# A change to a kernel

A Trainium2 kernel in raw Bass. Each change is traced through the code before it is run; then its result is given, and at the end why.

## The inputs

From the reference program:

~~~python
kernel_name = 'mk_early_fusion_embed_d2_tok_img1024_r4_9e9d65'
~~~

The reference program's inputs, by name, type and shape:

~~~text
x: float32 [32, 3, 128, 128]
x_txt: int32 [32, 128]
L0_tok_W: float32 [768, 256]
L0_tok_b: float32 [256]
L0_txt_weight: float32 [50257, 256]
L0_attn_wq: float32 [256, 256]
L0_attn_wk: float32 [256, 256]
L0_attn_wv: float32 [256, 256]
L0_ffn_w_up: float32 [1024, 256]
L0_ffn_w_down: float32 [256, 1024]
L1_attn_omega: float32 [1, 1, 512]
L1_attn_Win: float32 [1024, 256]
L1_attn_Wl: float32 [512, 512]
L1_attn_bl: float32 [512]
L1_attn_Wv: float32 [512, 512]
L1_attn_bv: float32 [512]
L1_attn_Wout: float32 [256, 512]
L1_ffn_router_indices: int32 [512, 2]
L1_ffn_routing_weights: float32 [512, 8]
L1_ffn_gate_up_proj: float32 [8, 256, 512]
L1_ffn_gate_up_proj_bias: float32 [8, 512]
L1_ffn_down_proj: float32 [8, 256, 256]
L1_ffn_down_proj_bias: float32 [8, 256]
~~~

## The kernel

This version passes the check below. Parts that the changes do not touch are left out, as marked.

~~~python
from contextlib import ExitStack
import concourse.bass as bass
from concourse import mybir
ALU = mybir.AluOpType
ACT = mybir.ActivationFunctionType
F32 = mybir.dt.float32
F32R = mybir.dt.float32r
I32 = mybir.dt.int32
U32 = mybir.dt.uint32
AX_X = mybir.AxisListType.X
P = 128
NB = 32
D = 256
# ... lines 14 to 16 left out
T = N_IMG + N_TXT
# ... lines 18 to 24 left out
DI = 512
IC = DI // P
STEPS = 16
BLOCKS = T // STEPS
BT = STEPS * NB
BTILES = BT // P
# ... lines 31 to 35 left out
MT = 512
LIMIT = 7.0
ALPHA = 1.702
def wait(eng, sem, count):
    if isinstance(count, int) and count <= 0:
        return
    eng.wait_ge(sem, count)
def settle(eng):
    eng.nop(nofuse=True)
class Names:
    pass
def part_a(nc, W, io, consts):
    with ExitStack() as ctx:
        def sb(name, shape, dt=F32):
            return ctx.enter_context(nc.sbuf_tensor(name, shape, dt))
# ... lines 51 to 90 left out
        ps = ctx.enter_context(nc.psum_tensor("psA", [P, 8, 512], F32))
# ... lines 92 to 96 left out
        for name in """tern_in stage_in0 stage_in1 ids_in0 ids_in1 w_hi w_lo w_abs_parts w_abs w_alpha w_alpha_ps w_sum w_sign const_in mask_zero mask_ready
                merge_ps qk_in qk_ready
                patch_in patch_hi patch_lo tok_done emb_img text_in0 text_in1 ln_stats ln_aggr ln_ve ln_rstd ln_out xT_done
                x_hi x_lo t_done t_hi t_lo v_done v_hi v_lo score_done max_done negmax_done exp_done pT_done pT_hi
                pT_lo pv_done rinv_done h1_done ln2_stats ln2_aggr ln2_pair ln2_roots ln2_den ln2_scale ln2_out
                x2T_done x2_hi x2_lo up_done gelu_done sq_done ffn_hi ffn_lo sqsum_done ss_done ms_done rms_done
                rden_done rscale_done down_done h2_done stored""".split():
# ... lines 104 to 107 left out
        for src, hi, lo in ((io["tokW"], tok_h, tok_l), (io["wvT"], wv_h, wv_l), (io["WinT"], W.in_h, W.in_l),
                            (io["WlT"], W.l_h, W.l_l), (io["WvT"], W.v_h, W.v_l), (io["WoutT"], W.out_h, W.out_l)):
# ... lines 110 to 114 left out
        tern = [(io["upT"], 0, flat(up_w)), (io["downT"], 1, flat(dn_w))]
        block = ctx.enter_context(nc.Block())
        def run(eng, step):
            for g in (-2, -1, 0, 1):
                step(g, g % 2, g // 2)
            with eng.Fori(1, G // 2 - 2) as pair_:
                step(2 * pair_, 0, pair_)
                step(2 * pair_ + 1, 1, pair_)
            for g in range(G - 4, G):
                step(g, g % 2, g // 2)
        def has(g, k):
            return not isinstance(g, int) or 0 <= g + k < G
# ... lines 127 to 131 left out
        def _(sp):
            sp.dma_start(bias_tok[:], io["tokb"]).then_inc(s["const_in"], 16)
            sp.dma_start(wq[:], io["wq"]).then_inc(s["qk_in"], 16)
            sp.dma_start(wk[:], io["wk"]).then_inc(s["qk_in"], 16)
            for n, (src, _, _) in enumerate(tern):
                if n:
                    sp.wait_ge(s["w_sum"], 2 * n)
                sp.dma_start(stage[:], src).then_inc(s["tern_in"], 16)
            sp.wait_ge(s["w_sum"], 4)
            for n, (src, _, _, cols) in enumerate(chunks):
                if n >= 2:
                    sp.wait_ge(s["w_lo"], n - 1)
                sp.dma_start(stage_half[n % 2][:, 0:cols], src).then_inc(stage_in[n % 2], 16)
            for k in range(2):
                sp.dma_start(ids[:, k, :], io["ids"][k]).then_inc(ids_in[k], 16)
            def step(g, sl, pr):
                if has(g, 2):
                    wait(sp, s["patch_lo"], g + 2)
                    wait(sp, s["patch_hi"], g + 2)
                    sp.dma_start(patches[:], io["patches"][g + 2]).then_inc(s["patch_in"], 16)
                if has(g, 3) and has(g, 1):
                    sp.wait_ge(text_in[1 - sl], 32 * (pr + 1 + sl))
                    sp.dma_start(ids[:, 1 - sl, :], io["ids"][g + 3]).then_inc(ids_in[1 - sl], 16)
                if has(g, 0):
                    sp.wait_ge(s["h2_done"], g + 1)
                    for j in range(2):
                        sp.dma_start(io["h2"][2 * g + j, 0:N_IMG, :],
                                     h[j * N_IMG:(j + 1) * N_IMG, sl, 0, :]).then_inc(s["stored"], 16)
                        sp.dma_start(io["h2"][2 * g + j, N_IMG:T, :], h[:, sl, 1 + j, :]).then_inc(s["stored"], 16)
            run(sp, step)
            sp.wait_ge(s["stored"], 64 * G)
        @block.gpsimd
        def _(pool):
# ... lines 165 to 177 left out
            def gathers(g, sl, half):
                pool.wait_ge(ids_in[sl], 16 * (half + 1))
                wait(pool, s["h1_done"], g - 1)
                settle(pool)
                for j in range(2):
                    pool.indirect_dma_start(
                        emb[:, sl, 1 + j, :], None, io["table"],
# ... lines 185 to 193 left out
            def step(g, sl, pr):
                def chunk_lo(c):
                    k = FC * g + c
                    pool.wait_ge(s["ffn_hi"], k + 1)
                    nc.gpsimd.tensor_tensor(act_l[:, c, :], act[:, c % 2, :], act_h[:, c, :].bitcast(F32),
                                            ALU.subtract).then_inc(s["ffn_lo"], 1)
# ... lines 200 to 202 left out
                if has(g, 2):
                    pool.wait_ge(s["patch_hi"], g + 3)
                    nc.gpsimd.tensor_tensor(pat_l[:], patches[:], pat_h[:].bitcast(F32),
                                            ALU.subtract).then_inc(s["patch_lo"], 1)
# ... lines 207 to 215 left out
                if has(g, 1):
# ... lines 217 to 222 left out
                    nc.gpsimd.tensor_tensor(roots[:], pair[:], halfpow[:, 0:1, 0:TILES].to_broadcast([P, 2, TILES]),
# ... lines 224 to 227 left out
            run(pool, step)
        @block.scalar
        def _(sc):
# ... lines 231 to 254 left out
            def step(g, sl, pr):
                n = g + 1
                if has(g, 1):
                    hi(xT_h[:], XT[:, :, 0:GT], s["x_hi"], s["xT_done"], s["score_done"], n)
# ... lines 259 to 261 left out
                if has(g, 1):
                    hi(tT_h[:], ps[:, 2:4, 0:GT], s["t_hi"], s["t_done"], s["score_done"], n)
                    hi(v_h[:], VO[:, 0:TILES * D].rearrange("p (a b) -> p a b", a=TILES), s["v_hi"], s["v_done"], s["pv_done"], n)
# ... lines 265 to 267 left out
                if has(g, 1):
                    sc.wait_ge(s["negmax_done"], n + 1)
                    wait(sc, s["rinv_done"], n)
                    for i in range(TILES):
                        last = nc.scalar.activation(prob[:, i, :], prob[:, i, :], ACT.Exp, bias=negmax[:, i:i + 1],
# ... lines 273 to 279 left out
            run(sc, step)
        @block.vector
        def _(v):
            for n, (_, _, out) in enumerate(tern):
# ... lines 284 to 289 left out
                nc.vector.tensor_scalar(half_alpha[:, n:n + 1], ps[:, 7, n:n + 1], 0.5 / (D * FF), None,
                                        ALU.mult).then_inc(s["w_alpha"], 1)
                v.wait_ge(s["w_alpha"], n + 1)
                for half in range(2):
                    col = slice(1024 * half, 1024 * half + 1024)
                    k = 2 * n + half
                    wait(v, s["w_sum"], k)
                    nc.vector.tensor_scalar(tern_tmp[:], stage[:, col], -1.0, half_alpha[:, n:n + 1], ALU.mult,
                                            ALU.is_gt).then_inc(s["w_sign"], 1)
                    v.wait_ge(s["w_sign"], k + 1)
                    last = nc.vector.scalar_tensor_tensor(out=out[:, col], in0=stage[:, col],
                                                          scalar=half_alpha[:, n:n + 1], in1=tern_tmp[:],
                                                          op0=ALU.is_gt, op1=ALU.subtract)
                    last.then_inc(s["w_sum"], 1)
            for n, (_, hi_, lo_, cols) in enumerate(chunks):
                v.wait_ge(s["w_hi"], n + 1)
                nc.vector.tensor_tensor(lo_, stage_half[n % 2][:, 0:cols], hi_.bitcast(F32),
                                        ALU.subtract).then_inc(s["w_lo"], 1)
            v.wait_ge(s["qk_ready"], 1)
            nc.vector.scalar_tensor_tensor(out=qk_l[:], in0=SC[:, 0:DC * D].rearrange("p (a b) -> p a b", a=DC),
                                           scalar=float(D) ** -0.5, in1=qk_h[:].bitcast(F32), op0=ALU.mult,
                                           op1=ALU.subtract).then_inc(s["qk_ready"], 1)
            v.wait_ge(s["const_in"], 16)
            v.wait_ge(s["mask_ready"], 1)
            def lo(out, in_, hi_, got, done, g):
                v.wait_ge(got, g + 1)
                nc.vector.tensor_tensor(out, in_, hi_, ALU.subtract).then_inc(done, 1)
# ... lines 317 to 327 left out
            def step(g, sl, pr):
# ... lines 329 to 346 left out
                if has(g, 1):
# ... lines 348 to 355 left out
                    nc.vector.tensor_scalar(negmax[:], rowmax[:], -1.0, None, ALU.mult).then_inc(s["negmax_done"], 1)
# ... lines 357 to 370 left out
                if has(g, 1):
                    lo(pT_l[:], ps[:, 0:2, :].rearrange("p a b -> p (a b)")[:, 0:5 * P]
                       .rearrange("p (a b) -> p a b", a=5), pT_h[:].bitcast(F32), s["pT_hi"], s["pT_lo"], n)
                    nc.vector.reciprocal(rinv[:], rowsum[:]).then_inc(s["rinv_done"], 1)
                if has(g, 2):
                    v.wait_ge(s["ln_rstd"], m + 1)
                    v.wait_ge(s["ln_aggr"], m + 1)
                    wait(v, s["xT_done"], m)
                    for i in range(TILES):
                        last = nc.vector.tensor_scalar(xn[:, i, :], emb[:, sl, i, :], moments[:, i, 0:1],
                                                       rstd[:, i:i + 1], ALU.subtract, ALU.mult)
                    last.then_inc(s["ln_out"], 1)
                if has(g, 0):
                    v.wait_ge(s["ss_done"], g + 1)
                    nc.vector.tensor_scalar(ms[:], ps[:, 7, D:D + TILES], 1.0 / FF, None, ALU.mult).then_inc(s["ms_done"], 1)
                if has(g, 1):
                    v.wait_ge(s["pv_done"], n + 1)
                    v.wait_ge(s["rinv_done"], n + 1)
                    wait(v, s["stored"], 64 * (n - 1))
                    for i in range(TILES):
                        last = nc.vector.scalar_tensor_tensor(out=h[:, other, i, :], in0=VO[:, i * D:(i + 1) * D],
                                                              scalar=rinv[:, i:i + 1], in1=emb[:, other, i, :],
                                                              op0=ALU.mult, op1=ALU.add)
# ... lines 394 to 403 left out
                if has(g, 0):
# ... lines 405 to 407 left out
                    nc.vector.reciprocal(rscale[:], rden[:]).then_inc(s["rscale_done"], 1)
                if has(g, 1):
                    v.wait_ge(s["ln2_roots"], n + 1)
                    nc.vector.scalar_tensor_tensor(out=den2[:], in0=roots[:, 1, :], scalar=RMS_EPS, in1=roots[:, 0, :],
                                                   op0=ALU.mult, op1=ALU.add).then_inc(s["ln2_den"], 1)
                    v.wait_ge(s["ln2_den"], n + 1)
                    nc.vector.reciprocal(scale2[:], den2[:]).then_inc(s["ln2_scale"], 1)
                    v.wait_ge(s["ln2_scale"], n + 1)
                    wait(v, s["x2T_done"], n)
                    for i in range(TILES):
                        last = nc.vector.tensor_scalar(xn2[:, i, :], h[:, other, i, :], moments2[:, i, 0:1],
                                                       scale2[:, i:i + 1], ALU.subtract, ALU.mult)
                    last.then_inc(s["ln2_out"], 1)
                if has(g, 0):
                    v.wait_ge(s["down_done"], g + 1)
                    v.wait_ge(s["rscale_done"], g + 1)
                    for i in range(TILES):
                        last = nc.vector.scalar_tensor_tensor(out=h[:, sl, i, :],
                                                              in0=ps[:, 6 + i // 2, (i % 2) * D:(i % 2 + 1) * D],
                                                              scalar=rscale[:, i:i + 1], in1=h[:, sl, i, :],
                                                              op0=ALU.mult, op1=ALU.add)
# ... lines 429 to 431 left out
            run(v, step)
        @block.tensor
        def _(pe):
# ... lines 435 to 463 left out
            def down(g, i):
# ... lines 465 to 469 left out
                for c in range(FC):
                    if i == 0:
                        pe.wait_ge(s["ffn_lo"], FC * g + c + 1)
                    for x in (act_h, act_l):
                        last = nc.tensor.matmul(ps[:, 6 + i // 2, (i % 2) * D:(i % 2 + 1) * D],
                                                x[:, c, i * P:(i + 1) * P], dn_w[:, c, :],
                                                start=(c == 0 and x is act_h), stop=(c == FC - 1 and x is act_l))
                return last
            def step(g, sl, pr):
                n, m = g + 1, g + 2
                if has(g, 1):
# ... lines 481 to 485 left out
                    last.then_inc(s["xT_done"], 1)
# ... lines 487 to 489 left out
                if has(g, 1):
# ... lines 491 to 505 left out
                    last.then_inc(s["v_done"], 1)
# ... lines 507 to 533 left out
                if has(g, 1):
                    pe.wait_ge(s["exp_done"], n + 1)
                    pairs = ((0, 0), (1, 0), (1, 1), (2, 0), (2, 1))
                    for k, (i, half) in enumerate(pairs):
                        last = nc.tensor.transpose(ps[:, k // 4, (k % 4) * P:(k % 4 + 1) * P],
                                                   prob[:, i, half * P:(half + 1) * P], ident[:])
# ... lines 540 to 568 left out
            run(pe, step)
def part_b(nc, W, io, consts):
    with ExitStack() as ctx:
        def sb(name, shape, dt=F32):
            return ctx.enter_context(nc.sbuf_tensor(name, shape, dt))
        ident, ones, halfpow = consts.ident, consts.ones, consts.halfpow
        ln_in = sb("B_ln_in", [P, BTILES, D])
        res = sb("B_residual", [P, 2, BTILES, D])
        stats, moments = sb("B_stats", [P, BTILES, 6]), sb("B_moments", [P, BTILES, 2])
        ve, rstd = sb("B_var_eps", [P, BTILES]), sb("B_rstd", [P, BTILES])
        x_h, x_l = sb("B_x_hi", [P, DC, BT], F32R), sb("B_x_lo", [P, DC, BT], F32R)
        xi_h, xi_l = sb("B_xi_hi", [P, IC, BT], F32R), sb("B_xi_lo", [P, IC, BT], F32R)
        drive = sb("B_xi_then_drive", [P, 2, IC, BT])
        lam = sb("B_lam", [P, 2, IC, BT])
        vv_ = sb("B_v", [P, 2, IC, BT])
        refl = sb("B_reflection", [P, 2, IC, BT])
        gate = sb("B_gate", [P, 2, IC, BT])
        tmp = sb("B_tanh", [P, 2, BT])
        vsq = sb("B_v_squared", [P, BT])
        vsum = sb("B_v_squared_sum", [P, BT])
        inv = sb("B_two_over_vv", [P, BT])
        hs = sb("B_states", [P, IC, BT])
        prod, m_, g_, w_ = (sb("B_" + x, [P, IC, NB]) for x in ("prod", "decayed", "driven", "reflected"))
        dots = sb("B_dots", [P, NB])
        ytmp = sb("B_y", [P, IC, P])
# ... lines 594 to 646 stand in the diff
        def rows(t, n, q=None):
            if q is None:
                return t[:, bass.ds(n * STEPS, STEPS), :].rearrange("b (q r) d -> q b r d", q=BTILES)
            return t[:, bass.ds(n * STEPS + 4 * q, 4), :]
# ... lines 651 to 670 stand in the diff
            def piece(kind, k, n, sl, half):
                if kind == "xi":
                    pool.wait_ge(s["xi_hi"], 4 * n + k + 1)
                    nc.gpsimd.tensor_tensor(xi_l[:, k, :], drive[:, sl, k, :], xi_h[:, k, :].bitcast(F32),
                                            ALU.subtract).then_inc(s["xi_lo"], 1)
# ... lines 676 to 691 stand in the diff
                    wait(pool, s["y_lo"], 4 * n + k)
                    nc.gpsimd.tensor_tensor(ytmp[:], gate[:, sl, :, tile(k)], hs[:, :, tile(k)],
                                            ALU.mult).then_inc(s["y_done"], 1)
                if kind == "ysplit":
                    pool.wait_ge(s["y_hi"], 4 * n + k + 1)
                    nc.gpsimd.tensor_tensor(y_l[:, k % 2, :, :], ytmp[:], y_h[:, k % 2, :, :].bitcast(F32),
                                            ALU.subtract).then_inc(s["y_lo"], 1)
                if kind == "ln":
                    pool.wait_ge(s["ln_aggr"], n + 1)
                    settle(pool)
                    nc.gpsimd.tensor_scalar(ve[:], moments[:, :, 1], LN_EPS, None, ALU.add).then_inc(s["ln_ve"], 1)
                    pool.wait_ge(s["ln_ve"], n + 1)
                    wait(pool, s["ln_out"], n)
                    nc.gpsimd.tensor_tensor(rstd[:], ve[:], halfpow[:, 1, 0:BTILES], ALU.pow).then_inc(s["ln_rstd"], 1)
            run(pool, piece)
        @block.scalar
        def _(sc):
            sc.wait_ge(s["c1"], 1)
            nc.scalar.activation(sp_[:, 1, :], sp_[:, 0, :], ACT.Exp, scale=-1.0).then_inc(s["c2"], 1)
            sc.wait_ge(s["c3"], 1)
            nc.scalar.activation(sp_[:, 3, :], sp_[:, 2, :], ACT.Ln).then_inc(s["c4"], 1)
            sc.wait_ge(s["half_ready"], 2)
            def piece(kind, k, n, sl, half):
                if kind == "xi":
                    sc.wait_ge(s["win_done"], 8 * n + k + 1)
                    wait(sc, s["h_done"], 16 * (n - 1))
                    nc.scalar.activation(drive[:, sl, k, :], ps[:, bank(k), :], ACT.Copy).then_inc(s["xi_copy"], 1)
                    wait(sc, s["vproj_done"], 8 * n)
                    nc.scalar.activation(xi_h[:, k, :], ps[:, bank(k), :], ACT.Copy).then_inc(s["xi_hi"], 1)
                if kind == "z":
                    sc.wait_ge(s["win_done"], 8 * n + 4 + k + 1)
                    wait(sc, s["z_gate"], 4 * n + k - 1)
                    if k < 2:
                        wait(sc, s["lam_done"], 4 * n)
                    nc.scalar.activation(tmp[:, k % 2, :], ps[:, bank(4 + k), :], ACT.Tanh,
                                         scale=0.5).then_inc(s["z_tanh"], 1)
                if kind == "l" and k % 2 == 1:
                    m = k // 2
                    sc.wait_ge(s["l_done"], 8 * n + k + 1)
                    if m < 2:
                        sc.wait_ge(s["z_gate"], 4 * n + 3 + m)
                    else:
                        sc.wait_ge(s["lam_done"], 4 * n + m - 1)
                    nc.scalar.activation(tmp[:, m % 2, :], ps[:, bank(8 + m), :], ACT.Tanh, scale=0.5,
                                         bias=vec[:, 1, m:m + 1]).then_inc(s["l_tanh"], 1)
                    sc.wait_ge(s["l_tanh"], 4 * n + m + 1)
                    wait(sc, s["h_done"], 16 * (n - 1))
                    nc.scalar.activation(lam[:, sl, m, :], tmp[:, m % 2, :], ACT.Exp, scale=sp_[:, 7, m:m + 1],
                                         bias=sp_[:, 7, m:m + 1]).then_inc(s["lam_done"], 1)
# ... lines 741 to 748 stand in the diff
                    else:
                        wait(sc, s["vsum_done"], 3 * n + m - 1)
# ... lines 751 to 756 stand in the diff
                    nc.scalar.activation(y_h[:, k % 2, :, :], ytmp[:], ACT.Copy).then_inc(s["y_hi"], 1)
                if kind == "turned":
                    sc.wait_ge(s["xT_done"], n + 1)
                    wait(sc, s["win_done"], 8 * n)
                    nc.scalar.activation(x_h[:], ps[:, 0:2, :], ACT.Copy).then_inc(s["x_hi"], 1)
            run(sc, piece)
        @block.vector
        def _(v):
            v.wait_ge(s["vec_in"], 16)
            omega = vec[:, 0, :]
# ... lines 767 to 773 stand in the diff
            v.wait_ge(s["c3"], 1)
            v.wait_ge(s["c4"], 1)
            nc.vector.tensor_scalar(sp_[:, 4, :], sp_[:, 2, :], -1.0, None, ALU.add).then_inc(s["c5"], 1)
            v.wait_ge(s["c5"], 1)
            nc.vector.tensor_scalar(sp_[:, 5, :], sp_[:, 4, :], 0.0, None, ALU.is_equal).then_inc(s["c5"], 1)
            v.wait_ge(s["c5"], 2)
            nc.vector.tensor_tensor(sp_[:, 4, :], sp_[:, 4, :], sp_[:, 5, :], ALU.add).then_inc(s["c5"], 1)
            nc.vector.tensor_tensor(sp_[:, 3, :], sp_[:, 3, :], sp_[:, 5, :], ALU.add).then_inc(s["c5"], 1)
            v.wait_ge(s["c5"], 4)
            nc.vector.reciprocal(sp_[:, 6, :], sp_[:, 4, :]).then_inc(s["c6"], 1)
            nc.vector.tensor_tensor(sp_[:, 2, :], sp_[:, 1, :], sp_[:, 3, :], ALU.mult).then_inc(s["c6"], 1)
            v.wait_ge(s["c6"], 2)
            nc.vector.tensor_tensor(sp_[:, 0, :], sp_[:, 2, :], sp_[:, 6, :], ALU.mult).then_inc(s["c7"], 1)
            v.wait_ge(s["c7"], 1)
            nc.vector.scalar_tensor_tensor(out=sp_[:, 1, :], in0=omega, scalar=0.0, in1=sp_[:, 0, :], op0=ALU.max,
# ... lines 789 to 795 stand in the diff
            def ahead(n, sl, t):
                prev = col(hs, (t - 1) % STEPS)
# ... lines 798 to 805 stand in the diff
                        gate_piece(k - 1, n, sl)
                if kind == "l" and k == 0:
# ... lines 808 to 831 stand in the diff
                    ahead(n, sl, 0)
                if kind == "scan":
# ... lines 834 to 843 stand in the diff
                                            ALU.mult).then_inc(s["w_done"], 1)
                    v.wait_ge(s["w_done"], 16 * n + k + 1)
                    v.wait_ge(s["driven_done"], 16 * n + k + 1)
                    nc.vector.tensor_tensor(col(hs, k), g_[:], w_[:], ALU.subtract).then_inc(s["h_done"], 1)
                    if k + 1 < STEPS:
                        ahead(n, sl, k + 1)
                if kind == "res":
                    v.wait_ge(s["wout_done"], 4 * n + k + 1)
                    v.wait_ge(res_in[sl], 64 * (half + 1))
                    nc.vector.scalar_tensor_tensor(out=res[:, sl, k, :], in0=ps[:, 6, (k % 2) * D:(k % 2 + 1) * D],
                                                   scalar=0.5, in1=res[:, sl, k, :], op0=ALU.mult,
                                                   op1=ALU.add).then_inc(s["res_done"], 1)
                if kind == "ln":
                    v.wait_ge(s["ln_in"], 64 * (n + 1))
                    for q in range(BTILES):
                        last = nc.vector.bn_stats(stats[:, q, :], ln_in[:, q, :])
# ... lines 860 to 865 left out
                if kind == "apply":
                    v.wait_ge(s["ln_rstd"], n + 1)
                    v.wait_ge(s["ln_aggr"], n + 1)
                    for q in range(BTILES):
                        last = nc.vector.tensor_scalar(ln_in[:, q, :], ln_in[:, q, :], moments[:, q, 0:1],
                                                       rstd[:, q:q + 1], ALU.subtract, ALU.mult)
                    last.then_inc(s["ln_out"], 1)
                if kind == "turned":
                    v.wait_ge(s["x_hi"], n + 1)
                    nc.vector.tensor_tensor(x_l[:], ps[:, 0:2, :], x_h[:].bitcast(F32), ALU.subtract).then_inc(s["x_lo"], 1)
            def gate_piece(k, n, sl):
                v.wait_ge(s["z_tanh"], 4 * n + k + 1)
                wait(v, s["y_done"], 4 * (n - 1))
                nc.vector.scalar_tensor_tensor(out=gate[:, sl, k, :], in0=tmp[:, k % 2, :], scalar=1.0,
                                               in1=ps[:, bank(4 + k), :], op0=ALU.add,
                                               op1=ALU.mult).then_inc(s["z_gate"], 1)
            run(v, piece)
        @block.tensor
        def _(pe):
            def part(out, lh, ll, rh, rl, ks, first_, last_):
                terms = [t for k in ks for t in ((lh(k), rh(k)), (lh(k), rl(k)), (ll(k), rh(k)))]
                for i, (a, b) in enumerate(terms):
                    last = nc.tensor.matmul(out, a, b, start=(first_ and i == 0), stop=(last_ and i == len(terms) - 1))
                return last
            def win(k, j, n):
                return part(ps[:, bank(j), :], lambda c: W.in_h[:, c, j * P:(j + 1) * P],
                            lambda c: W.in_l[:, c, j * P:(j + 1) * P],
                            lambda c: x_h[:, c, :], lambda c: x_l[:, c, :], range(DC), True, True)
            def half_product(wh, wl, j, k):
                m = k // 2
                ks = range(0, IC // 2) if k % 2 == 0 else range(IC // 2, IC)
                return part(ps[:, bank(j), :], lambda c: wh[:, c, m * P:(m + 1) * P], lambda c: wl[:, c, m * P:(m + 1) * P],
                            lambda c: xi_h[:, c, :], lambda c: xi_l[:, c, :], ks, k % 2 == 0, k % 2 == 1)
            def piece(kind, k, n, sl, half):
# ... lines 900 to 906 stand in the diff
                if kind == "z":
                    if k < 3:
                        pe.wait_ge(s["xi_hi"], 4 * n + k + 2)
                    else:
                        pe.wait_ge(s["z_gate"], 4 * n + 1)
                    win(k, 4 + k, n).then_inc(s["win_done"], 1)
                if kind == "l":
                    m = k // 2
                    if k == 0:
                        pe.wait_ge(s["xi_lo"], 4 * n + 4)
                    if k % 2 == 0:
                        if m < 3:
                            pe.wait_ge(s["z_gate"], 4 * n + m + 2)
                        else:
                            pe.wait_ge(s["l_tanh"], 4 * n + 1)
                    half_product(W.l_h, W.l_l, 8 + m, k).then_inc(s["l_done"], 1)
                if kind == "v":
                    m = k // 2
                    if k % 2 == 0:
# ... lines 926 to 932 stand in the diff
                    wait(pe, s["sum_done"], 16 * n + k)
                    nc.tensor.matmul(ps[:, 7, 0:IC * NB], ones[:], prod[:].rearrange("p g b -> p (g b)"), start=True,
# ... lines 935 to 941 stand in the diff
                    wait(pe, s["res_done"], 4 * n + k)
                    part(ps[:, 6, (k % 2) * D:(k % 2 + 1) * D], lambda c: y_h[:, k % 2, c, :],
                         lambda c: y_l[:, k % 2, c, :], lambda c: W.out_h[:, c, :], lambda c: W.out_l[:, c, :],
                         range(IC), True, True).then_inc(s["wout_done"], 1)
                if kind == "turn":
                    pe.wait_ge(s["ln_out"], n + 1)
                    wait(pe, s["x_lo"], n)
                    for q in range(BTILES):
                        for c in range(DC):
                            last = nc.tensor.transpose(ps[:, c, tile(q)], ln_in[:, q, c * P:(c + 1) * P], ident[:])
                    last.then_inc(s["xT_done"], 1)
            run(pe, piece)
def part_c(nc, io, consts):
    MQ = MT // P
    with ExitStack() as ctx:
        def sb(name, shape, dt=F32):
            return ctx.enter_context(nc.sbuf_tensor(name, shape, dt))
# ... lines 959 to 973 left out
        ps = ctx.enter_context(nc.psum_tensor("psC", [P, 8, 512], F32))
        s = {}
        for name in """h_in const_in raw_in0 raw_in1 stats aggr ve rstd normed xT x_hi x_lo cast eq eq_sum wc wcT wcT_copy
                bias bias_added w_hi w_lo gu gate_b up_b up_c tanh glu act a_hi a_lo down acc stored""".split():
            s[name] = ctx.enter_context(nc.semaphore("C_" + name))
        with nc.Block() as clearing:
            @clearing.sync
            def _(sp):
                for sem_ in s.values():
                    sp.sem_clear(sem_)
        raw_in = [s["raw_in0"], s["raw_in1"]]
        rows = io["out"].rearrange("b t d -> (b t) d")[0:MT, :].rearrange("(q p) d -> p q d", p=P)
        block = ctx.enter_context(nc.Block())
        @block.sync
        def _(sp):
            sp.dma_start(acc[:], rows).then_inc(s["h_in"], 16)
            for a, b in ((picked, io["picked"]), (weights, io["routing"]), (b_up, io["up_bias"]), (b_dn, io["down_bias"])):
                sp.dma_start(a[:], b).then_inc(s["const_in"], 16)
            for e in range(E_N):
                if e >= 2:
                    sp.wait_ge(s["w_lo"], e - 1)
                sp.dma_start(raw[:, e % 2, :], io["experts"][e]).then_inc(raw_in[e % 2], 16)
            sp.wait_ge(s["acc"], MQ * E_N)
            sp.dma_start(rows, acc[:]).then_inc(s["stored"], 16)
            sp.wait_ge(s["stored"], 16)
        @block.gpsimd
        def _(pool):
            def split(e):
                pool.wait_ge(s["w_hi"], e + 1)
                nc.gpsimd.tensor_tensor(w_l[:, e % 2, :], raw[:, e % 2, :], w_h[:, e % 2, :].bitcast(F32),
                                        ALU.subtract).then_inc(s["w_lo"], 1)
            split(0)
# ... lines 1006 to 1009 left out
            split(1)
            for e in range(E_N):
                pool.wait_ge(s["a_hi"], e + 1)
                nc.gpsimd.tensor_tensor(a_l[:, e % 2, :, :], glu[:], a_h[:, e % 2, :, :].bitcast(F32),
                                        ALU.subtract).then_inc(s["a_lo"], 1)
                if e + 2 < E_N:
                    split(e + 2)
        @block.scalar
        def _(sc):
            def split(e):
                sc.wait_ge(raw_in[e % 2], 16 * (e // 2 + 1))
                if e >= 2:
                    sc.wait_ge(s["down"], MQ * (e - 1))
                nc.scalar.activation(w_h[:, e % 2, :], raw[:, e % 2, :], ACT.Copy).then_inc(s["w_hi"], 1)
            split(0)
            split(1)
            sc.wait_ge(s["xT"], 1)
            nc.scalar.activation(x_h[:], ps[:, 0:2, :], ACT.Copy).then_inc(s["x_hi"], 1)
            for e in range(E_N):
# ... lines 1029 to 1037 left out
                if e + 2 < E_N:
                    split(e + 2)
        @block.vector
        def _(v):
# ... lines 1042 to 1059 left out
            nc.vector.tensor_tensor(wc[:], wc[:], weights[:], ALU.mult).then_inc(s["wc"], 1)
            v.wait_ge(s["rstd"], 1)
            v.wait_ge(s["aggr"], 1)
            for q in range(MQ):
                last = nc.vector.tensor_scalar(xn[:, q, :], acc[:, q, :], moments[:, q, 0:1], rstd[:, q:q + 1],
                                               ALU.subtract, ALU.mult)
            last.then_inc(s["normed"], 1)
            v.wait_ge(s["x_hi"], 1)
            nc.vector.tensor_tensor(x_l[:], ps[:, 0:2, :], x_h[:].bitcast(F32), ALU.subtract).then_inc(s["x_lo"], 1)
            v.wait_ge(s["wcT"], 1)
            nc.vector.tensor_copy(wcT[:].rearrange("p a b -> p (a b)"), ps[0:E_N, 6, :]).then_inc(s["wcT_copy"], 1)
            v.wait_ge(s["bias"], 1)
# ... lines 1072 to 1075 left out
            def combine(e):
                for q in range(MQ):
                    v.wait_ge(s["down"], MQ * e + q + 1)
                    wait(v, s["acc"], MQ * (e - 1) + q + 1)
                    nc.vector.scalar_tensor_tensor(out=acc[:, q, :], in0=ps[:, (6, 7, 0, 1)[q], 0:D],
                                                   scalar=wc[:, q, e:e + 1], in1=acc[:, q, :], op0=ALU.mult,
                                                   op1=ALU.add).then_inc(s["acc"], 1)
            for e in range(E_N):
# ... lines 1084 to 1101 left out
                for m in range(2):
# ... lines 1103 to 1105 left out
                    nc.vector.scalar_tensor_tensor(out=glu[:, m, :], in0=th[:, m, :], scalar=1.0, in1=gate[:, m, :],
                                                   op0=ALU.add, op1=ALU.mult).then_inc(s["glu"], 1)
                    v.wait_ge(s["glu"], 2 * e + m + 1)
                    v.wait_ge(s["up_c"], 2 * e + m + 1)
                    nc.vector.scalar_tensor_tensor(out=glu[:, m, :], in0=glu[:, m, :], scalar=0.5, in1=up[:, m, :],
                                                   op0=ALU.mult, op1=ALU.mult).then_inc(s["act"], 1)
            combine(E_N - 1)
        @block.tensor
        def _(pe):
# ... lines 1115 to 1133 left out
            last.then_inc(s["bias"], 1)
# ... lines 1135 to 1158 left out
def program(nc, io):
    with ExitStack() as ctx:
        consts, W = Names(), Names()
        def sb(name, shape, dt=F32):
            return ctx.enter_context(nc.sbuf_tensor(name, shape, dt))
# ... lines 1164 to 1166 left out
        W.l_h, W.l_l = sb("Wl_hi", [P, IC, DI], F32R), sb("Wl_lo", [P, IC, DI], F32R)
        W.v_h, W.v_l = sb("Wv_hi", [P, IC, DI], F32R), sb("Wv_lo", [P, IC, DI], F32R)
        W.out_h, W.out_l = sb("Wout_hi", [P, IC, D], F32R), sb("Wout_lo", [P, IC, D], F32R)
# ... lines 1170 to 1183 left out
        part_a(nc, W, io, consts)
        part_b(nc, W, io, consts)
        part_c(nc, io, consts)
def kernel(x, x_txt, L0_tok_W, L0_tok_b, L0_txt_weight, L0_attn_wq, L0_attn_wk, L0_attn_wv, L0_ffn_w_up,
# ... lines 1188 to 1192 left out
    from concourse.bass_utils import run_bass_kernel_spmd as run
    def rows(a):
        a = np.asarray(a)
        c = a.shape[0] // P
        return a.reshape(c, P, -1).transpose(1, 0, 2).reshape(P, -1)
    x = np.asarray(x)
    pat = x.reshape(G, 2, 3, 8, 16, 8, 16).transpose(0, 2, 4, 6, 1, 3, 5).reshape(G, KPC, P, P).transpose(0, 2, 1, 3)
    vectors = np.stack([np.asarray(a).reshape(IC, P).T for a in (L1_attn_omega, L1_attn_bl, L1_attn_bv)], axis=1)
# ... lines 1201 to 1205 left out
    experts = np.concatenate([np.stack([rows(gu[e]) for e in range(E_N)]),
                              np.stack([rows(dn[e]) for e in range(E_N)])], axis=-1)
    arrays = {
        "patches": pat, "ids": np.asarray(x_txt).reshape(G, 2, P).transpose(0, 2, 1),
        "tokW": rows(L0_tok_W), "tokb": np.broadcast_to(np.asarray(L0_tok_b), (P, D)), "table": L0_txt_weight,
        "wq": rows(L0_attn_wq), "wk": rows(L0_attn_wk), "wvT": rows(np.asarray(L0_attn_wv).T),
        "upT": rows(np.asarray(L0_ffn_w_up).T), "downT": rows(np.asarray(L0_ffn_w_down).T),
        "vectors": vectors, "WinT": rows(np.asarray(L1_attn_Win).T), "WlT": rows(np.asarray(L1_attn_Wl).T),
        "WvT": rows(np.asarray(L1_attn_Wv).T), "WoutT": rows(np.asarray(L1_attn_Wout).T),
# ... lines 1215 to 1220 left out
    io, ins = {}, {}
    for name, a in arrays.items():
        a = np.ascontiguousarray(np.asarray(a))
        ins[f"in_{name}"] = a
        io[name] = nc.dram_tensor(f"in_{name}", a.shape, mybir.dt.from_np(a.dtype), kind="ExternalInput").ap()
    io["wq"] = io["wq"].rearrange("p (k n) -> p k n", k=DC)
    io["wk"] = io["wk"].rearrange("p (k n) -> p k n", k=DC)
    io["h2"] = nc.dram_tensor("layer0_out", (NB, T, D), F32, kind="Internal").ap()
    io["out"] = nc.dram_tensor("out_dram", (NB, T, D), F32, kind="ExternalOutput").ap()
    program(nc, io)
    r = run(nc, [ins], core_ids=[0])
    return r.results[0]["out_dram"]
~~~

## The check

Each version is built for the chip and then run in the instruction-level simulator with its race detector on. The run must end, and the outputs must be finite and agree with the reference within bounds. A version can fail by a data race, a semaphore race, a deadlock, NaN or inf, wrong values, a read of memory that it has not written, or a refusal by the build. The simulator fills memory that was never written with NaN and refuses most reads of bytes that still belong to an earlier tile.

## Change 1, to the kernel above

~~~diff
--- before.py
+++ after.py
@@ -594,53 +594,40 @@
         y_h, y_l = sb("B_y_hi", [P, 2, IC, P], F32R), sb("B_y_lo", [P, 2, IC, P], F32R)
         vec = sb("B_channel_vectors", [P, 3, IC])
         sp_ = sb("B_softplus", [P, 8, IC])
-        first = sb("B_past_first", [P, 1])
         ps = ctx.enter_context(nc.psum_tensor("psB", [P, 8, 512], F32))
         s = {}
         for name in """ln_in res_in0 res_in1 ln_stats ln_aggr ln_ve ln_rstd ln_out xT_done x_hi x_lo win_done l_done vproj_done
                 xi_copy xi_hi xi_lo z_tanh z_gate l_tanh lam_done lam_first drive_done v_done vsq_done vsum_done vv_done inv_done
                 lv_done refl_done prod_done decay_done driven_done dot_done sum_done w_done h_done y_done y_hi y_lo
-                wout_done res_done stored vec_in half_ready c1 c2 c3 c4 c5 c6 c7 first_set h_zero""".split():
+                wout_done res_done stored vec_in half_ready c1 c2 c3 c4 c5 c6 c7 h_zero""".split():
             s[name] = ctx.enter_context(nc.semaphore("B_" + name))
         res_in = [s["res_in0"], s["res_in1"]]
         def at(q, r):
             return slice(q * P + r, (q + 1) * P, 4)
         def tile(q):
             return slice(q * P, (q + 1) * P)
-        order = [("xi", 0), ("xi", 1), ("xi", 2), ("xi", 3), ("start", 0)]
-        for m in range(IC):
-            order += [("z", m), ("scan", m)]
-        order += [("y", 0)]
-        extras = {1: [("ysplit", 0)], 2: [("wout", 0), ("drive", 0)], 3: [("y", 1)], 4: [("drive", 1), ("res", 0), ("ln", 0)],
-                  5: [("ysplit", 1)], 6: [("wout", 1), ("drive", 2)], 7: [("y", 2)], 8: [("res", 1), ("drive", 3)],
-                  9: [("ysplit", 2), ("apply", 0)], 10: [("wout", 2)], 11: [("y", 3), ("turn", 0)],
-                  12: [("res", 2), ("vsum", 1)], 13: [("ysplit", 3), ("turned", 0)], 14: [("vsum", 2)],
-                  15: [("vsum", 3), ("wout", 3), ("vv", 0), ("res", 3)]}
-        for i in range(16):
-            order += [("l" if i < 8 else "v", i % 8)]
-            if i < 12:
-                order += [("scan", i + 4)]
-            order += extras.get(i, [])
+        order = """load_ln.0 xi.0 vv.0 xi.1 inv.0 start.0 xi.2 late_wout.3 inv.1 inv.2 inv.3 xi.3 scan.0 late_res.3 load_res.0
+                z.0 scan.1 z.1 scan.2 z.2 scan.3 y.0 z.3 scan.4 l.0 ysplit.0 l.1 scan.5 l.2 scan.6 wout.0
+                l.3 scan.7 y.1 drive.0 res.0 l.4 scan.8 ysplit.1 l.5 drive.1 ln.0 wout.1 l.6 scan.9 l.7 scan.10 drive.2 res.1
+                v.0 scan.11 y.2 v.1 drive.3 apply.0 ysplit.2 v.2 scan.12 wout.2 v.3 turn.0 scan.13 res.2
+                v.4 turned.0 v.5 scan.14 vsum.1 v.6 scan.15 y.3 vsum.2 v.7 ysplit.3 vsum.3""".split()
+        order = [(kind, int(k)) for kind, k in (w.split(".") for w in order)]
         def part_of(kind):
-            return {"xi": 1, "z": 1, "l": 1, "v": 1, "drive": 1, "vsum": 1, "vv": 1,
-                    "ln": 2, "apply": 2, "turn": 2, "turned": 2}.get(kind, 0)
-        def run(eng, piece, begin=None):
+            return {"xi": 1, "z": 1, "l": 1, "v": 1, "drive": 1, "vsum": 1, "load_res": 1, "late_wout": -1, "late_res": -1,
+                    "ln": 2, "apply": 2, "turn": 2, "turned": 2, "load_ln": 2}.get(kind, 0)
+        def run(eng, piece):
             def step(n, sl, half):
-                if begin is not None:
-                    begin(n, sl)
                 for kind, k in order:
                     off = part_of(kind)
                     if not isinstance(n, int) or 0 <= n + off < BLOCKS:
-                        piece(kind, k, n + off, (sl + off) % 2, half + (sl + off) // 2)
+                        piece(kind.removeprefix("late_"), k, n + off, (sl + off) % 2, half + (sl + off) // 2)
             for n in (-2, -1, 0, 1):
                 step(n, n % 2, n // 2)
             with eng.Fori(1, BLOCKS // 2 - 1) as half_:
                 step(2 * half_, 0, half_)
                 step(2 * half_ + 1, 1, half_)
-            for n in (BLOCKS - 2, BLOCKS - 1):
+            for n in (BLOCKS - 2, BLOCKS - 1, BLOCKS):
                 step(n, n % 2, n // 2)
-        def exists(n, k):
-            return not isinstance(n, int) or 0 <= n + k < BLOCKS
         def bank(j):
             return 5 if j == 15 else 2 + j % 3
         block = ctx.enter_context(nc.Block())
@@ -651,20 +638,19 @@
         @block.sync
         def _(sp):
             sp.dma_start(vec[:], io["vectors"]).then_inc(s["vec_in"], 16)
-            def begin(n, sl):
-                if exists(n, 2):
-                    wait(sp, s["xT_done"], n + 2)
+            def piece(kind, k, n, sl, half):
+                if kind == "load_ln":
+                    wait(sp, s["xT_done"], n)
                     for q in range(BTILES):
-                        sp.dma_start(ln_in[:, q, :], rows(io["h2"], n + 2, q)).then_inc(s["ln_in"], 16)
-                if exists(n, 1):
-                    wait(sp, s["stored"], 64 * n)
+                        sp.dma_start(ln_in[:, q, :], rows(io["h2"], n, q)).then_inc(s["ln_in"], 16)
+                if kind == "load_res":
+                    wait(sp, s["stored"], 64 * (n - 1))
                     for q in range(BTILES):
-                        sp.dma_start(res[:, 1 - sl, q, :], rows(io["h2"], n + 1, q)).then_inc(res_in[1 - sl], 16)
-            def piece(kind, k, n, sl, half):
+                        sp.dma_start(res[:, sl, q, :], rows(io["h2"], n, q)).then_inc(res_in[sl], 16)
                 if kind == "res":
                     sp.wait_ge(s["res_done"], 4 * n + k + 1)
                     sp.dma_start(rows(io["out"], n, k), res[:, sl, k, :]).then_inc(s["stored"], 16)
-            run(sp, piece, begin)
+            run(sp, piece)
             sp.wait_ge(s["stored"], 64 * BLOCKS)
         @block.gpsimd
         def _(pool):
@@ -676,16 +662,18 @@
                 if kind == "v" and k % 2 == 1:
                     m = k // 2
                     pool.wait_ge(s["v_done"], 4 * n + m + 1)
-                    pool.wait_ge(s["lam_first"], n + 1)
+                    pool.wait_ge(s["lam_done"], 4 * n + m + 1)
+                    if isinstance(n, int) and n == 0:
+                        pool.wait_ge(s["lam_first"], m + 1)
                     wait(pool, s["h_done"], 16 * (n - 1))
                     nc.gpsimd.tensor_tensor(refl[:, sl, m, :], lam[:, sl, m, :], vv_[:, sl, m, :],
                                             ALU.mult).then_inc(s["lv_done"], 1)
-                if kind == "vv":
-                    pool.wait_ge(s["inv_done"], n + 1)
+                if kind == "inv":
+                    pool.wait_ge(s["inv_done"], 4 * n + k + 1)
                     pool.wait_ge(s["lv_done"], 4 * n + 4)
-                    for m in range(IC):
-                        nc.gpsimd.tensor_tensor(refl[:, sl, m, :], refl[:, sl, m, :], inv[:],
-                                                ALU.mult).then_inc(s["refl_done"], 1)
+                    part = refl[:, sl, :, tile(k)]
+                    nc.gpsimd.tensor_tensor(part, part, inv[:, tile(k)].rearrange("p (o b) -> p o b", o=1)
+                                            .to_broadcast([P, IC, P]), ALU.mult).then_inc(s["refl_done"], 1)
                 if kind == "y":
                     pool.wait_ge(s["h_done"], 16 * n + 4 * k + 4)
                     pool.wait_ge(s["z_gate"], 4 * n + 4)
@@ -741,8 +729,6 @@
                 if kind == "v" and k % 2 == 1:
                     m = k // 2
                     sc.wait_ge(s["vproj_done"], 8 * n + k + 1)
-                    nc.scalar.activation(vv_[:, sl, m, :], ps[:, bank(12 + m), :], ACT.Identity,
-                                         bias=vec[:, 2, m:m + 1]).then_inc(s["v_done"], 1)
                     if m == 0:
                         wait(sc, s["vv_done"], n)
                         out = vsum
@@ -751,6 +737,8 @@
                         out = vsq
                     nc.scalar.activation(out[:], ps[:, bank(12 + m), :], ACT.Square,
                                          bias=vec[:, 2, m:m + 1]).then_inc(s["vsq_done"], 1)
+                    nc.scalar.activation(vv_[:, sl, m, :], ps[:, bank(12 + m), :], ACT.Identity,
+                                         bias=vec[:, 2, m:m + 1]).then_inc(s["v_done"], 1)
                 if kind == "ysplit":
                     sc.wait_ge(s["y_done"], 4 * n + k + 1)
                     wait(sc, s["wout_done"], 4 * n + k - 1)
@@ -767,7 +755,6 @@
             nc.vector.scalar_tensor_tensor(out=sp_[:, 0, :], in0=omega, scalar=-1.0, in1=omega, op0=ALU.mult,
                                            op1=ALU.max).then_inc(s["c1"], 1)
             nc.vector.tensor_scalar(vec[:, 1, :], vec[:, 1, :], 0.5, None, ALU.mult).then_inc(s["half_ready"], 1)
-            nc.vector.memset(first[:], 0.0).then_inc(s["first_set"], 1)
             nc.vector.memset(hs[:], 0.0).then_inc(s["h_zero"], 1)
             v.wait_ge(s["c2"], 1)
             nc.vector.tensor_scalar(sp_[:, 2, :], sp_[:, 1, :], 1.0, None, ALU.add).then_inc(s["c3"], 1)
@@ -789,7 +776,6 @@
                                            op1=ALU.add).then_inc(s["c7"], 1)
             v.wait_ge(s["c7"], 2)
             nc.vector.tensor_scalar(sp_[:, 7, :], sp_[:, 1, :], -C_DECAY / 2, None, ALU.mult).then_inc(s["half_ready"], 1)
-            v.wait_ge(s["first_set"], 1)
             v.wait_ge(s["h_zero"], 1)
             def col(buf, t):
                 return buf[:, :, at(t // 4, t % 4)]
@@ -798,8 +784,6 @@
                 wait(v, s["h_done"], 16 * n + t)
                 nc.vector.tensor_tensor(prod[:], col(vv_[:, sl], t), prev, ALU.mult).then_inc(s["prod_done"], 1)
                 nc.vector.tensor_tensor(m_[:], col(lam[:, sl], t), prev, ALU.mult).then_inc(s["decay_done"], 1)
-                v.wait_ge(s["decay_done"], 16 * n + t + 1)
-                nc.vector.tensor_tensor(g_[:], m_[:], col(drive[:, sl], t), ALU.subtract).then_inc(s["driven_done"], 1)
             def piece(kind, k, n, sl, half):
                 if kind == "z":
                     if k:
@@ -808,24 +792,21 @@
                     gate_piece(3, n, sl)
                 if kind == "drive":
                     v.wait_ge(s["lam_done"], 4 * n + k + 1)
-                    nc.vector.tensor_scalar(lam[:, sl, k, at(0, 0)], lam[:, sl, k, at(0, 0)], first[:, 0:1], None,
-                                            ALU.mult).then_inc(s["c1"], 1)
-                    v.wait_ge(s["c1"], 4 * n + k + 2)
+                    if isinstance(n, int) and n == 0:
+                        nc.vector.memset(lam[:, sl, k, at(0, 0)], 0.0).then_inc(s["lam_first"], 1)
+                        v.wait_ge(s["lam_first"], k + 1)
                     v.wait_ge(s["xi_lo"], 4 * n + k + 1)
                     last = nc.vector.scalar_tensor_tensor(out=drive[:, sl, k, :], in0=lam[:, sl, k, :], scalar=1.0,
                                                           in1=drive[:, sl, k, :], op0=ALU.subtract, op1=ALU.mult)
                     last.then_inc(s["drive_done"], 1)
-                    if k == IC - 1:
-                        nc.vector.memset(first[:], 1.0).then_inc(s["lam_first"], 1)
-                        v.wait_ge(s["lam_first"], n + 1)
                 if kind == "vsum":
                     v.wait_ge(s["vsq_done"], 4 * n + k + 1)
                     wait(v, s["vsum_done"], 3 * n + k - 1)
                     nc.vector.tensor_tensor(vsum[:], vsum[:], vsq[:], ALU.add).then_inc(s["vsum_done"], 1)
-                if kind == "vv":
+                if kind == "inv":
                     v.wait_ge(s["vv_done"], n + 1)
-                    wait(v, s["refl_done"], 4 * n)
-                    nc.vector.reciprocal(inv[:], ps[:, 5, :]).then_inc(s["inv_done"], 1)
+                    wait(v, s["refl_done"], 4 * (n - 1) + k + 1)
+                    nc.vector.reciprocal(inv[:, tile(k)], ps[:, 5, tile(k)]).then_inc(s["inv_done"], 1)
                 if kind == "start":
                     v.wait_ge(s["v_done"], 4 * n + 4)
                     v.wait_ge(s["drive_done"], 4 * n + 4)
@@ -834,10 +815,11 @@
                     v.wait_ge(s["dot_done"], 16 * n + k + 1)
                     nc.vector.tensor_reduce(dots[:], ps[:, 7, 0:IC * NB].rearrange("p (g b) -> p b g", g=IC), AX_X,
                                             ALU.add).then_inc(s["sum_done"], 1)
+                    v.wait_ge(s["decay_done"], 16 * n + k + 1)
+                    nc.vector.tensor_tensor(g_[:], m_[:], col(drive[:, sl], k), ALU.subtract).then_inc(s["driven_done"], 1)
                     v.wait_ge(s["sum_done"], 16 * n + k + 1)
-                    if k == 0:
-                        v.wait_ge(s["refl_done"], 4 * n + 4)
                     if k % 4 == 0:
+                        v.wait_ge(s["refl_done"], 4 * n + k // 4 + 1)
                         wait(v, s["y_done"], 4 * (n - 1) + k // 4 + 1)
                     nc.vector.tensor_tensor(w_[:], col(refl[:, sl], k),
                                             dots[:].rearrange("p (o b) -> p o b", o=1).to_broadcast([P, IC, NB]),
@@ -900,7 +882,7 @@
                 if kind == "xi":
                     pe.wait_ge(s["x_lo"], n + 1)
                     if k < 3:
-                        wait(pe, s["vsq_done"], 4 * (n - 1) + k + 1)
+                        wait(pe, s["v_done"], 4 * (n - 1) + k + 1)
                     else:
                         pe.wait_ge(s["xi_hi"], 4 * n + 1)
                     win(k, k, n).then_inc(s["win_done"], 1)
@@ -926,7 +908,7 @@
                         if m < 3:
                             pe.wait_ge(s["l_tanh"], 4 * n + m + 2)
                         else:
-                            wait(pe, s["inv_done"], n)
+                            wait(pe, s["inv_done"], 4 * n)
                     half_product(W.v_h, W.v_l, 12 + m, k).then_inc(s["vproj_done"], 1)
                 if kind == "scan":
                     pe.wait_ge(s["prod_done"], 16 * n + k + 1)
@@ -935,7 +917,7 @@
                                      stop=True).then_inc(s["dot_done"], 1)
                 if kind == "vv":
                     pe.wait_ge(s["vsum_done"], 3 * n + 3)
-                    pe.wait_ge(s["vsq_done"], 4 * n + 4)
+                    pe.wait_ge(s["v_done"], 4 * n + 4)
                     nc.tensor.matmul(ps[:, 5, :], consts.halves[:], vsum[:], start=True, stop=True).then_inc(s["vv_done"], 1)
                 if kind == "wout":
                     pe.wait_ge(s["y_lo"], 4 * n + k + 1)
~~~

### Trace

1. Hunks in order.
 - a. Buffer `first` and semaphore `first_set` go. `order` becomes a literal list with new kinds `load_ln`, `load_res`, `inv`, `late_wout`, `late_res`; `vv` and `inv` get offset 0, late kinds -1. `run` loses `begin` and gains a step n = BLOCKS.
 - b. SP: loads of `ln_in` and `res` become pieces.
 - c. Pool: `lv` waits for `lam_done`, and for `lam_first` in block 0; the `refl` scaling is by 128-column tile k, on `inv[:, tile(k)]`.
 - d. ScalarE: Square (`vsq_done`) now precedes Identity (`v_done`).
 - e. VectorE: `first` memset and its wait go; `g_` moves from `ahead` into `scan`; `drive` zeroes a `lam` column by memset in block 0 only; reciprocal is per tile; `refl_done` is waited for every four steps.
 - f. TensorE: `xi` and `vv` wait on `v_done`; `v` waits `inv_done` 4n.

2. Offsets. T = BLOCKS*16, and the list runs n = -2..BLOCKS. At n = -2 only offset 2 runs, at n = -1 offsets 1 and 2, and at n = BLOCKS only offset -1. The Fori covers pairs 1..BLOCKS//2-2, that is n = 2..BLOCKS-3, followed by BLOCKS-2, BLOCKS-1 and BLOCKS. BLOCKS must be even, as before. At n = BLOCKS-2 offset 2 fails the range test, as it should. In the Fori the largest n+2 is BLOCKS-1. Late pieces first run at n = 0 as -1, which is skipped. For sl = 0, off = -1: (sl+off)%2 = 1 and half + (-1)//2 = half-1, correct for block n-1.

3. Changed offset of `vv`. `vv` is now listed at offset 1 by `part_of`: ""vsum": 1, "load_res": 1" precedes it only in text; the new dict reads `"drive": 1, "vsum": 1, "load_res": 1`, so `vv` falls to 0. In iteration n, `vv.0` is for block n and waits `vsum_done` 3n+3, made in iteration n-1 by `vsum.3`. Its producer comes earlier in every stream. Step 1's "offset 0" stands.

4. Every kind must appear in full. scan 0..15: 0,1,2,3,4 | 5,6 | 7,8 | 9,10 | 11,12,13,14,15, complete. l.0..7 and v.0..7 are complete. y, ysplit, drive and vsum 1..3 are complete. wout is late 3 plus 0,1,2; res likewise. `xi`, `z`, `inv` have four each. `ln`, `apply`, `turn`, `turned`, `start` and both loads have one each.

5. TensorE order and banks. bank(0..3) = 2,3,4,2; bank(4..7) = 3,4,2,3; bank(8..11) = 4,2,3,4; bank(12..15) = 2,3,4,5. `xi` k<3 into 2,3,4 waits `v_done` 4(n-1)+k+1, the Identity on banks 12..14 of the previous block. Does the Square also finish? ScalarE is strict FIFO, and with Identity last in order its completion follows Square; the wait is on the last reader. Bank 5: `v` with m = 3 waits `inv_done` 4n, meaning all four reciprocals of block n-1. Here `v` is at offset 1, so block n in iteration n-1, and those reciprocals ran in that iteration's `inv`. Then `vv` writes bank 5 after `v_done` 4n+4, the last reader of vproj there. Closed.

6. Is the vector read of `vsq` and `vsum` affected? `vsum` by Square m = 0 waits `vv_done` n: block n, with `vv` of n-1 done in the same iteration's start. The unchanged `vsq_done` wait in `vsum` gives the data. TensorE's `vv` needs `vsum` only, covered by `vsum_done`. Closed.

7. `vsq` reuse: for m≥1 ScalarE waits `vsum_done` 3n+m-1 (in the m≥1 arm). m = 1 asks 3n, m = 2 asks 3n+1, from `vsum.1`. List order: `v.3` Square m=1; `vsum.1` after `v.5`; but `v.5` on ScalarE is m=2, needing `vsum.1`. VectorE reaches `vsum.1` after scan.14 without depending on `v.5`: its own stream does nothing at `v`. TensorE `v.6` needs nothing from m=2. m = 3 on ScalarE (`v.7`) needs `vsum.2`, which needs `vsq_done` of m=2. VectorE before it has scan.15, and `y.3` is not VectorE's. No cycle.

8. PE stream stalls. `late_wout.3` of n-1 in bank 6 waits `y_lo` 4(n-1)+4 and `res_done` 4(n-1)+3. Pool: `y.3` and `ysplit.3` closed the prior iteration's list. Pool's `ysplit.3` waits `y_hi` from ScalarE's `ysplit.3`, last there. Pool then has `inv.0`, later. Pool `y.3` precedes `lv` m = 3 (`v.7`), which waits `v_done`. `y.3` needs `h_done` of scan.15. VectorE reaches it before `vsum.2`. Fine. `res.2` on VectorE stands between scan.13 and scan.14 and waits `wout_done` from `wout.2`, placed earlier on PE. `wout.2` needs Pool `ysplit.2`, which needs ScalarE `ysplit.2`, and that needs `wout_done` 4n+1. Closed.

9. Deadlock by scan order across engines. VectorE `scan.k` waits `dot_done`, given by PE `scan.k` after `prod_done` from `ahead(k)`, done in VectorE `scan.k-1` or `start`. PE between scan.0 and scan.1 has `z.0` of n+1, waiting `xi_hi` 4(n+1)+2. ScalarE's `xi` waits `h_done` 16((n+1)-1) = 16n, reached before scan.0 of n. PE `z.3` waits `z_gate` 4(n+1)+1, issued by VectorE at `z.1` (`gate_piece(0)`). gate 0 waits `y_done` 4n of block n-1's end, satisfied by Pool's prior list. PE `l.6` waits `l_tanh` 4(n+1)+1, from ScalarE `l.1`, which needs `z_gate` +3. VectorE's gate(2), gate(3) occur at `z.3`, and its previous scans 0..3 lie before. Can gate(3) wait on PE `z.3`, which precedes PE scan.4? Yes, in order. ScalarE `l.3` needs `z_gate` +4; `l.5` and `l.7` wait `lam_done`. Closed.

10. `l.0` on VectorE: "if kind == "l" and k == 0" calls `gate_piece(3,...)`. List: `z.3 scan.4 l.0`. ScalarE tanh for z.3 waits `z_gate` 4n+2, fine. PE `l.0` waits `z_gate` 4n+2 and `xi_lo` 4n+4. PE `l.2` waits `z_gate` +3 (m=1), issued at VectorE `z.3`; `l.4` waits +4, from `l.0`. Closed.
 Pool's `xi_lo` pieces sit in `xi` before; `xi` k=3 on Pool follows `inv.0`..`inv.3`, which wait `inv_done` only from VectorE. VectorE `inv.0` needs `vv_done`, from PE `vv` after `xi.0`. VectorE `inv.1` waits `refl_done` 4(n-1)+2, past. Closed. PE `xi.3` needs `xi_hi` 4n+1, and ScalarE `xi` needs `vproj_done` 8n: prior. Closed.

11. `refl` race. Pool writes `refl` tile k after `lv_done` 4n+4 (same-engine RAW covered). VectorE's `w_` reads col(refl,t) with at(t//4,...), within tile t//4, after `refl_done` 4n+k//4+1. Matches. WAR: `lv` for the same slot waits `h_done` 16(n-1), where `n` is the block two after the slot's prior user n-2; all its scans are done. The `inv` tile WAR is `refl_done` 4(n-1)+k+1. Closed.

12. Block-0 `lam_first`. In `drive` the memset of lam column zero follows `lam_done` k+1; the scalar product then waits `lam_first` k+1. Pool `lv` waits `lam_first` m+1. The read of lam for n≥1 waits `lam_done` by k. `ahead` reads lam after `drive_done` and, in the same stream, `lam_first` was waited. Does a lam multiply by zero matter in Python's `isinstance(n, int)`: block 0 is run at n=-1, a Python int. Values: drive at t=0 is (0-1)*drive, the same as before. The reflection term for block 0 step 0 is lam*vv = 0 likewise. `c1` is no longer incremented; its other wait, `c1` ≥ 1, remains. Closed.

13. `g_` move. `g_` is written in scan k after `decay_done` 16n+k+1; earlier `g_` read was by the h subtract of k-1, ordered by `ahead`'s wait `h_done` 16n+t. `m_` overwrite by the next `ahead` happens after `h_done`, which itself waits `driven_done`. `w_` reads `dots` after `sum_done`; PE's next matmul waits `sum_done` 16n+k. `drive` slot WAR: ScalarE waits `h_done` 16(n-1), implying g of n-2 done. Closed.

14. ScalarE `xi` at block n+1 writes `drive` in the other slot; `lam` likewise. `vv_` Identity in `v` has no new wait, and slot reuse by n-2: `lv` and `prod` readers. Any ScalarE `l` wait `h_done` 16(n-1) precedes it, which covers `prod` of n-2 through dot, w and h; `lv` of n-2 through `refl_done`, w, h. Closed.

15. SP loads. `load_ln` at offset 2 waits `xT_done` n: all transposes of the prior block. `load_res` for block n+1 waits `stored` 64n, that is blocks ≤ n-1 complete. It follows `late_res.3` in the list, whose store is issued there, so 64n is reachable.
 `stored` counts: could other stores meet it? Before `load_res` in program order exactly blocks up to n-1 were issued, so 64n needs all of them. `res_in[sl]` counts 64 per slot use, with four DMAs; the next fill of that slot is two blocks on. `ln_in` for n+2 waits `ln_in` 64(n+1), and next loads follow `xT_done`. Closed.
 First load of `res` block 0 is at n=-1 with `wait` 0 skipped, slot 0. Block 0's `half` is -1 + (1+1)//2 = 0. Closed.

16. `late_res` at n = BLOCKS: VectorE waits `res_in[sl]` 64*(half+1); BLOCKS even gives sl 0, half BLOCKS//2, shifted to slot 1 and half-1. Correct. In the Fori, half is `half_ + (-1)`, a bass expression, and `wait` accepts non-ints. `res_done` wait on PE for `late_wout`: 4(n-1)+3, nonnegative.

17. `y_l`, `y_h` two slots: ScalarE `ysplit.k` waits `wout_done` 4n+k-1; for `ysplit.0` of n it needs 4n-1, given by wout.2 of n-1, which read slot 0. `ytmp` by `y.0` waits `y_lo` 4n. PSUM bank 6: `wout.0` waits `res_done` 4n, so both halves are read before. Bank 7 belongs to scan only. Banks 0 and 1: `turn` waits `x_lo` n; ScalarE `turned` reads `x_hi` after `win_done` 8n. `turned.0` for n+2 on ScalarE waits for block n+1's windows, issued before in the list. `x_l` on VectorE follows `x_hi`, so no window still reads it. Closed.

18. Bank 5 collision: four reciprocals read it, the later write waits for all. `vv` matmul vs `inv` readers of n-1: PE passed `v` m=3 wait `inv_done` 4(n-1)... for block n, `inv_done` 4n. Ordered. Operands: `part` and broadcast `[P, IC, P]` match refl's slice `[P, IC, 128]`. In-place elementwise on Pool with SBUF only is legal. The name `part` is local in Pool's `piece`; TensorE's `part` is another closure.

19. `y.0` of Pool in the new order precedes `lv`, and gate: it waits `z_gate` 4n+4, prior. `ln.0` on Pool sits after `drive.1`, waiting `ln_aggr` from VectorE; VectorE's `ln.0` follows `drive.1`, which waits `lam_done` of l.3 (m=1) and `xi_lo`. ScalarE l.3 sits before `ysplit.1`. `drive.0` on VectorE waits `lam_done` m=0, from `l.1`. `drive.2` waits l.5, `drive.3` l.7; PE reaches l.7 before v.0, and scan.10 between depends only on earlier VectorE work. `turned` on VectorE waits `x_hi` after PE `turn.0`, which needs `apply.0`. VectorE `apply.0` waits `ln_rstd`, from Pool `ln.0`, ahead of `v.1`. Closed.

20. Startup: `h_zero` precedes `ahead(0)`, and the previous state wraps to column 15. Lines between hunks that were omitted are not judged. The riskiest new access is VectorE's per-tile read of `refl`, closed by `v.wait_ge(s["refl_done"], 4 * n + k // 4 + 1)`; next is the reuse of banks 2 to 4, closed by `wait(pe, s["v_done"], 4 * (n - 1) + k + 1)`. No fault is established, so a pass is forecast, with residual risk in the reordered schedule.

Verdict before the run: it passes the check (chance of passing: 80 in 100).

### Result

The version passed the check.

## Why change 1 passed

A near version failed with a data race:

~~~text
PsumBankConflict: PSUM bank conflict (core 0): PE WRITE(psB) and the earlier Activation READ(psB) both use PSUM bank 5, partitions 0-31, and nothing orders them: the earlier instruction is Activation instruction #427 and engine PE is only synchronized with Activation instructions through #426.
Prior Instruction I-5022 : ACT Activation out=[dt.float32@B_v_set+1536:[[4096, 128], [1, 512]]] in=[dt.float32@psB_set+2560:[[4096, 128], [1, 512]], dt.float32@B_channel_vectors_set+11:[[12, 128], [1, 1]], 1, 0] func=ActivationFunctionType.Identity  update:S[B_v_done]++1
[cut]
~~~

From that version to this one:

~~~diff
--- before.py
+++ after.py
@@ -883,5 +883,5 @@
                     pe.wait_ge(s["x_lo"], n + 1)
                     if k < 3:
-                        wait(pe, s["vsq_done"], 4 * (n - 1) + k + 1)
+                        wait(pe, s["v_done"], 4 * (n - 1) + k + 1)
                     else:
                         pe.wait_ge(s["xi_hi"], 4 * n + 1)
@@ -918,5 +918,5 @@
                 if kind == "vv":
                     pe.wait_ge(s["vsum_done"], 3 * n + 3)
-                    pe.wait_ge(s["vsq_done"], 4 * n + 4)
+                    pe.wait_ge(s["v_done"], 4 * n + 4)
                     nc.tensor.matmul(ps[:, 5, :], consts.halves[:], vsum[:], start=True, stop=True).then_inc(s["vv_done"], 1)
                 if kind == "wout":
~~~

The change runs ScalarE's `Square` first and the `Identity` into `vv_` second, so the last reader of each V-projection bank now reports `v_done`, not `vsq_done`. Bank 5 (`bank(15)`) is the tightest place: TensorE's `vv` matmul writes `ps[:, 5, :]` as soon as its waits pass. The deciding line is `pe.wait_ge(s["v_done"], 4 * n + 4)`, which counts the fourth `Identity`, m = 3. Because ScalarE is strict FIFO, as the Trainium skill's PSUM page states, the earlier reads are covered too.

The near version kept `pe.wait_ge(s["vsq_done"], 4 * n + 4)` there. Its message names a PE write and Activation instruction #427 on bank 5, with PE synchronized only through #426. The printed prior instruction I-5022 is the `Identity` reading `psB_set+2560`, which is 5 x 512, into `B_v_set+1536`, which is 3 x 512, so m = 3. #426 is likely the m = 3 `Square`, and the PE write likely `vv`. The `vsum_done` wait does not help, since VectorE's `vsum` also follows only `vsq_done`.

In the kernel before the change the `vsq_done` wait was enough, because `Square` came after `Identity`. The rule that two engines need an order on one bank comes from the message and the PSUM page. The pass settles nothing about the chip.

The trace in hindsight. The forecast was right. Step 5 decided it: Identity is the last reader, and `vv` writes bank 5 after `v_done` 4n+4.

False steps:
- Step 2: "Late pieces first run at n = 0 as -1, which is skipped": a skipped piece does not run, and they first run at n = 1.
- Step 3: "`vv` is now listed at offset 1": it is absent from the new dict, giving 0, as the step then says.
- Step 9: "gate(2), gate(3) occur at `z.3`": gate 3 is at `l.0`, as step 10 has it.
- Step 12: "`c1` is no longer incremented": only `drive` stops incrementing it; the setup still has `op1=ALU.max).then_inc(s["c1"], 1)`, which the remaining wait needs.
- Step 15: "`ln_in` for n+2 waits `ln_in` 64(n+1)": it waits 64(n+3). "with `wait` 0 skipped": the count is -64.
- Step 17: "ScalarE `turned` reads `x_hi`": it reads banks 0 and 1, writes `x_h` and increments `x_hi`.

Step 20 ranked the `refl` read above bank reuse; the near run points to the bank. The pass settles the doubt about a cycle in the reordered schedule for the simulator.

To carry over. When two ScalarE reads of one PSUM bank swap places, check that each TensorE write reusing the bank waits on the semaphore of the read that is now last, or is ordered after that read through its other waits.
